# A change to a kernel

A Trainium2 kernel in raw Bass. Each change is traced through the code before it is run; then its result is given, and at the end why.

## The kernel

This version passes the check below. Parts that the changes do not touch are left out, as marked.

~~~python
from contextlib import ExitStack
import numpy as np
import concourse.bass as bass
from concourse import mybir
ALU = mybir.AluOpType
ACT = mybir.ActivationFunctionType
F32 = mybir.dt.float32
BF16 = mybir.dt.bfloat16
I32 = mybir.dt.int32
U32 = mybir.dt.uint32
AX_X = mybir.AxisListType.X
P = 128
B, T, C = 4, 2048, 256
H, L, DH = 16, 64, 16
KC = C // P
NTOK = B * T
NT = NTOK // P
TT = T // P
# ... lines 19 to 21 left out
BPS = T // BLK
EPS = 1e-5
HG = 4
NG = H // HG
NIT = B * NG
SLOT = 32
QB = 256
NJ = T // QB
COMBOS = [(0, 0), (0, 1), (1, 0), (1, 1), (0, 2), (2, 0)]
SROWS = 16 * len(COMBOS)
MROWS = 3
E, EZ, F = 8, 4, 512
ET = E + EZ
FC = F // P
# ... lines 36 to 41 left out
class Steps:
    def __init__(self, eng, sem):
        self.eng, self.sem, self.base, self.n = eng, sem, 0, 0
    def at(self, base):
        self.base, self.n = base, 0
    def mark(self, ins):
        self.n += 1
        ins.then_inc(self.sem, 1)
    def wait(self):
        self.eng.wait_ge(self.sem, self.base + self.n)
# ... lines 52 to 58 left out
def staged(eng, *stages):
    def turn(b, j):
        for lag, stage in stages:
            at = (b, j - lag) if j >= lag else (b - 1, j - lag + BPS)
            if not isinstance(b, int) or 0 <= at[0] < B:
                stage(*at)
    for j in range(BPS):
        turn(0, j)
    with eng.Fori(1, B) as b:
        for j in range(BPS):
            turn(b, j)
    for j in range(max(lag for lag, _ in stages)):
        turn(B, j)
def build(nc, a, out):
    d = {}
    with ExitStack() as ctx:
# ... lines 75 to 83 left out
        def sb(name, shape, dt=F32):
            return ctx.enter_context(nc.sbuf_tensor(name, shape, dt))
        ps = ctx.enter_context(nc.psum_tensor("ps", [P, 8, 512], F32))
# ... lines 87 to 120 left out
def setup(nc, a, k, wf, ps):
    with ExitStack() as ctx:
        def sb(name, shape, dt=F32):
            return ctx.enter_context(nc.sbuf_tensor(name, shape, dt))
        def sem(name):
            return ctx.enter_context(nc.semaphore(name))
# ... lines 127 to 138 left out
        ld_small, ld_down, ld_mod, up_zero, ld_up = (sem(f"s_{n}") for n in ("small", "down", "mod", "upz", "up"))
        sig_done, pe_unit, evac, dve_step = (sem(f"s_{n}") for n in ("sig", "pe", "evac", "dve"))
# ... lines 141 to 147 left out
        with nc.Block() as block:
# ... lines 149 to 173 left out
            def _(pe):
# ... lines 175 to 220 left out
                for x in range(3):
                    o = begin()
                    for c in range(KC):
                        for pair in range(H // 2):
                            at = c * C + 32 * pair
# ... lines 226 to 229 left out
            def _(dve):
# ... lines 231 to 239 left out
                dve.tensor_tensor(c_in[:, :], c_in[:, :], c_sig[:, :], ALU.mult).then_inc(dve_step, 1)
# ... lines 241 to 250 left out
                for b in range(B):
                    o = begin()
                    dve.tensor_copy(k["sbc"][:, b, 0, :], o[:, 0:C])
                    dve.tensor_scalar(k["sbc"][:, b, 1, :], o[:, C:2 * C], 1.0, None, ALU.add).then_inc(evac, 1)
# ... lines 255 to 260 left out
                dve.tensor_scalar(k["ca1"][:, :, :], k["mod"][:, 2:4, :], 1.0, None, ALU.add).then_inc(dve_step, 1)
                dve.tensor_scalar(g_sign[:, :, :, :], g_rows[:, :, :, :], 0.0, 2.0, ALU.is_ge, ALU.mult).then_inc(dve_step, 1)
                dve.wait_ge(dve_step, 4)
                dve.tensor_scalar(g_sign[:, :, :, :], g_sign[:, :, :, :], -1.0, None, ALU.add).then_inc(dve_step, 1)
                dve.wait_ge(dve_step, 5)
                dve.tensor_tensor(g_rows[:, :, :, :], g_rows[:, :, :, :], g_sign[:, :, :, :], ALU.mult).then_inc(dve_step, 1)
# ... lines 267 to 269 left out
                dve.tensor_tensor(g_rows[:, :, :, :], g_rows[:, :, :, :], g_sign[:, :, :, :], ALU.mult).then_inc(dve_step, 1)
                dve.wait_ge(dve_step, 8)
                dve.tensor_copy(k["gb"][:, :, :], g_rows[:, :, 1, :]).then_inc(dve_step, 1)
                for b in range(B):
                    for c in range(KC):
                        dve.tensor_tensor(k["wc"][:, b, c, :], wc_in[:, c, :], g_rows[:, b, 0, :],
                                          ALU.mult).then_inc(dve_step, 1)
def project(nc, a, d, k, wf, ps):
    with ExitStack() as ctx:
        def sb(name, shape, dt=F32):
            return ctx.enter_context(nc.sbuf_tensor(name, shape, dt))
        def sem(name):
            return ctx.enter_context(nc.semaphore("p_" + name))
        NM = H // 8
        X = range(2)
# ... lines 285 to 292 left out
        tab_ld, norm_step, std_done, hn_done, tr_done, ht_done, ones_done = (
            sem(n) for n in ("tab", "norm", "std", "hn", "tr", "ht", "ones"))
        qk_done, v_done, copy_done, vcopy_done, rope_step, cos_done, hi_done, mid_done, low_done = (
            sem(n) for n in ("qk", "v", "copy", "vcopy", "rope", "cos", "hi", "mid", "low"))
        x_ld = [sem(f"x{j}") for j in range(BPS)]
        st_parts = [sem(f"stp{j}") for j in range(2)]
        st_v = [sem(f"stv{j}") for j in range(2)]
# ... lines 300 to 302 left out
        NORM, ROPE = 3, 8
        hp, qk, vp = ps[:, 0:2, :], ps[:, 2:6, :], ps[:, 6:8, :]
        with nc.Block() as block:
            @block.sync
            def _(sp):
                sp.sem_inc(low_done, 4)
                sp.sem_inc(v_done, 2)
                sp.sem_inc(copy_done, 2)
                for s in (ht_done, vcopy_done, *st_parts, *st_v):
                    sp.sem_inc(s, 1)
                def load(b, j):
                    sp.dma_start(xin[:, j, :, :], x_v[bass.ds(b, 1), j].rearrange("o p j c -> (o p) j c")).then_inc(x_ld[j], 16)
# ... lines 315 to 345 left out
            def _(dve):
                dve.memset(vout[:, :, :, :, :], 1.0).then_inc(ones_done, 1)
                def norm(b, j):
# ... lines 349 to 358 left out
                def norm_end(b, j):
# ... lines 360 to 363 left out
                    for n in range(TPB):
                        ins = dve.tensor_scalar(xin[:, j, n, :], xin[:, j, n, :], mv[:, n, 0:1],
                                                rstd[:, n:n + 1], ALU.subtract, ALU.mult)
                    ins.then_inc(hn_done, 1)
                def rotate(b, j):
# ... lines 369 to 375 left out
                    for x in X:
                        dve.wait_ge(rope_step, ROPE * t + x + 1)
                        dve.tensor_tensor(rot[:, x], rot[:, x], wide(sin[:, None, tok:tok + BLK], 1, NM),
                                          ALU.mult).then_inc(rope_step, 1)
                def split(b, j):
                    t, par = BPS * b + j, j % 2
                    for x in X:
                        dve.wait_ge(rope_step, ROPE * t + x + 3)
                        dve.wait_ge(cos_done, 2 * t + x + 1)
                        dve.tensor_tensor(raw[:, par, x], raw[:, par, x], rot[:, x], ALU.add).then_inc(rope_step, 1)
# ... lines 386 to 388 left out
                staged(dve, (0, norm), (2, rotate), (0, norm_end), (2, split))
            @block.gpsimd
            def _(pool):
                pool.wait_ge(tab_ld, 32)
                def turn(b, j):
                    t, par, tok = BPS * b + j, j % 2, j * BLK
                    for x in X:
                        pool.wait_ge(rope_step, ROPE * t + x + 1)
                        pool.tensor_tensor(raw[:, par, x], raw[:, par, x], wide(cos[:, None, tok:tok + BLK], 1, NM),
                                           ALU.mult).then_inc(cos_done, 1)
# ... lines 399 to 404 left out
                staged(pool, (0, turn), (0, low))
            @block.scalar
            def _(act):
                act.wait_ge(ones_done, 1)
                def norm(b, j):
# ... lines 410 to 412 left out
                def modulate(b, j):
# ... lines 414 to 417 left out
                    for c in range(KC):
                        ins = act.activation(h_t[:, j % 2, c, :], hp[:, c, :], ACT.Identity, bias=k["mod"][:, c, bass.ds(b, 1)],
                                             scale=k["ca1"][:, c, bass.ds(b, 1)])
                    ins.then_inc(ht_done, 1)
                def copies(b, j):
                    t, par, n = BPS * b + j, j % 2, 2 * b + j // 2
                    for x in X:
                        act.wait_ge(qk_done, 2 * t + x + 1)
                        act.wait_ge(low_done, 2 * t + x + 1)
                        act.copy(raw[:, par, x], qk[:, NM * x:NM * (x + 1), :]).then_inc(copy_done, 1)
                    act.wait_ge(v_done, t + 3)
                    act.wait_ge(st_v[par], NV * n + 1)
                    act.copy(vout[:, par, :, :, 0:DH], vp.rearrange("p n (j h s) -> p (n j) h s", h=H, s=DH)).then_inc(vcopy_done, 1)
                def split(b, j):
                    t, par, n = BPS * b + j, j % 2, 2 * b + j // 2
                    for x in X:
                        act.wait_ge(rope_step, ROPE * t + x + 5)
                        act.wait_ge(st_parts[par], NPART * n + 1)
                        act.copy(parts[:, par, 0, x], raw[:, par, x]).then_inc(hi_done, 1)
                    for x in X:
                        act.wait_ge(rope_step, ROPE * t + x + 7)
                        act.copy(parts[:, par, 1, x], raw[:, par, x]).then_inc(mid_done, 1)
                staged(act, (0, norm), (1, modulate), (2, copies), (2, split))
            @block.tensor
            def _(pe):
# ... lines 443 to 466 left out
                staged(pe, (1, transposes), (2, products))
def attention(nc, d, k, ps):
    with ExitStack() as ctx:
        def sb(name, shape, dt=F32):
            return ctx.enter_context(nc.sbuf_tensor(name, shape, dt))
        def sem(name):
# ... lines 473 to 478 stand in the diff
        UNITS = [(i, g, c) for i in range(TT) for g in range(HG) for c in range(i // 4 + 1)]
        NUNIT = len(UNITS) + 2
        SPREAD = NS - 10
        cost = np.cumsum([min(512, P * (i + 1) - 512 * c) + 64 for i, _, c in UNITS])
        at_step = [[u for u in range(len(UNITS)) if min(int(cost[u] * SPREAD // cost[-1]), SPREAD - 1) == s] for s in range(NS)]
        MAX_STEP = SPREAD + 1
        NMAX = 9
        ks, qs = sb("ks", [P, R, HG, T], BF16), sb("qs", [P, R, HG, T], BF16)
        vs = sb("vs", [P, R, TT, HG * SLOT])
        probs = sb("probs", [P, NP, HG, QB])
        o_sb = sb("o_sb", [P, 2, QB])
        mxc, negm, res = sb("mxc", [P, HG, TT, 4]), sb("negm", [P, HG, TT]), sb("res", [P, HG, TT])
        mparts = sb("mparts", [P, MROWS, HG * TT], BF16)
        m_t = sb("m_t", [HG * TT, MROWS, P], BF16)
        zero = sb("zero", [P, 8 * C])
# ... lines 494 to 508 stand in the diff
                for r in range(R):
                    n = R * i + r
                    step((n + 1, (r + 1) % R), (n, r))
            step(None, (NIT - 1, (NIT - 1) % R))
# ... lines 513 to 519 stand in the diff
                sp.sem_inc(m_ld, 1)
                for r in range(2):
                    sp.sem_inc(o_st[r], 1)
                qv = d["q_parts"].rearrange("x b (g h) d t -> x (b g) d h t", h=HG)
                kv = d["k_parts"].rearrange("x b (g h) d t -> x (b g) d h t", h=HG)
                vv = d["v_ones"].rearrange("b g p j n -> (b g) p j n")
                ov = d["attn_t"].rearrange("b g p t -> (b g) p t")
                def load(n, r):
                    for m, (kp, qp) in enumerate(COMBOS):
                        sp.dma_start(ks[16 * m:16 * m + 16, r, :, :],
                                     kv[kp, bass.ds(n, 1)].rearrange("o d h t -> (o d) h t")).then_inc(ld[r], 16)
                        sp.dma_start(qs[16 * m:16 * m + 16, r, :, :],
                                     qv[qp, bass.ds(n, 1)].rearrange("o d h t -> (o d) h t")).then_inc(ld[r], 16)
                    sp.dma_start(vs[:, r, :, :], vv[bass.ds(n, 1)].rearrange("o p j n -> (o p) j n")).then_inc(ld[r], 16)
                def maxima(n, r):
                    sp.wait_ge(mt_done, n + 1)
                    for m in range(MROWS):
                        sp.dma_start(qs[SROWS + m:SROWS + m + 1, r, :, :].rearrange("o h (i t) -> o (h i) t", t=P),
                                     m_t[:, m, :]).then_inc(m_ld, 16)
                def step(a, b, more=True):
# ... lines 540 to 542 left out
                    for J in range(NJ):
                        if J == NJ - 1 and a is not None:
                            maxima(*a)
                        sp.wait_ge(o_done, NJ * n + J + 1 + 2)
                        sp.dma_start(ov[bass.ds(n, 1), :, J * QB:(J + 1) * QB].rearrange("o p t -> (o p) t"),
                                     o_sb[:, J % 2, :]).then_inc(o_st[J % 2], 16)
                    if more:
                        load(n + R, r)
                for n in range(R):
# ... lines 552 to 554 left out
                step((0, 0), None)
                full = (NIT - R) // R
                with sp.Fori(0, full) as i:
                    for r in range(R):
                        step((R * i + r + 1, (r + 1) % R), (R * i + r, r))
                for n in range(R * full, NIT):
                    step((n + 1, (n + 1) % R) if n + 1 < NIT else None, (n, n % R), n + R < NIT)
                for r in range(2):
# ... lines 563 to 568 stand in the diff
                with pool.Fori(0, NIT) as i:
                    pool.wait_ge(o_done, NJ * i + 2 + 1)
                    for rows in fills:
                        pool.dma_start(rows[bass.ds(i, 1)].rearrange("o p n -> (o p) n"), zero[:, :]).then_inc(zero_st, 16)
                for n, end in (("slot_x", NSLOT + 2 * P), ("slot_y", NSLOT + P)):
                    for at in range(FILL, end, P):
                        pool.dma_start(d[n][at:at + P, :], zero[:, 0:C]).then_inc(zero_st, 16)
                pool.wait_ge(zero_st, 16 * (2 * NIT + (NSLOT + 2 * P - FILL) // P + (NSLOT + P - FILL) // P))
            @block.tensor
            def _(pe):
                def unit(n, r, u):
# ... lines 580 to 586 stand in the diff
                    if diag:
                        ins = pe.matmul(o[:, w - P:w], k["identb"][:, :], k["mask_qk"][:, :], start=False, stop=True)
                    ins.then_inc(red_ready, 1)
                def max_rows(n, r):
                    for h in range(2):
                        u = len(UNITS) + h
# ... lines 593 to 599 stand in the diff
                def scores(n, r, s, heads):
                    J, j = STEPS[s]
                    lo = P if j == 2 * J + 1 else 0
                    if heads[0] == 0:
                        pe.wait_ge(exp_done, NS * n + s + 1)
                    for g in heads:
                        o = st_ps[:, s % 2, g, 0:QB - lo]
                        diag = j >= 2 * J
                        ins = pe.matmul(o, ks[0:SROWS + MROWS, r, g, j * P:(j + 1) * P],
                                        qs[0:SROWS + MROWS, r, g, J * QB + lo:(J + 1) * QB], start=True, stop=not diag)
                        if diag:
                            ins = pe.matmul(o[:, 0:P], k["identb"][:, :], k["mask_kq"][:, :], start=False, stop=True)
                    if heads[-1] == HG - 1:
                        ins.then_inc(st_ready, 1)
                def values(n, r, s):
# ... lines 615 to 624 stand in the diff
                    if isinstance(n, int):
                        pe.wait_ge(ld[r], LD * (n // R + 1))
                def step(a, b, count=None):
                    if a is not None:
                        pe.wait_ge(ld[a[1]], count)
                    if b is None:
                        for u in range(len(UNITS)):
# ... lines 632 to 634 left out
                    pe.wait_ge(m_ld, M_LD * n + M_LD + 1)
                    for s in range(NS):
# ... lines 637 to 641 left out
                        for u in units[1:2]:
                            unit(*a, u)
                        if s > 0:
                            values(n, r, s - 1)
                        for u in units[2:]:
                            unit(*a, u)
# ... lines 648 to 655 stand in the diff
                        step((n + 1, (r + 1) % R), (n, r), LD * i + LD * ((r + 1) // R + 1))
                step(None, (NIT - 1, (NIT - 1) % R))
            @block.scalar
            def _(act):
# ... lines 660 to 666 stand in the diff
                    n, r = b
                    for s in range(NS):
                        J, j = STEPS[s]
                        if s - 2 in LAST.values():
                            output(n, STEPS[s - 2][0])
                        w = P if j == 2 * J + 1 else QB
                        act.wait_ge(st_ready, NS * n + s + 1)
                        act.wait_ge(pv_done, NS * n + s + 1)
                        act.activation(probs[:, s % NP, :, 0:w], st_ps[:, s % 2, :, 0:w], ACT.Exp,
                                       scale=DH ** -0.5).then_inc(exp_done, 1)
                    output(n, NJ - 1)
# ... lines 678 to 700 stand in the diff
                    link(4, dve.tensor_tensor(res[:, :, :], negm[:, :, :], mp[:, 0], ALU.subtract))
                    link(5, dve.tensor_copy(mp[:, 1], res[:, :, :]))
                    link(6, dve.tensor_tensor(res[:, :, :], res[:, :, :], mp[:, 1], ALU.subtract))
                    link(7, dve.tensor_copy(mp[:, 2], res[:, :, :]))
                    dve.nop().then_inc(max_step, 2)
                def max_rows(n):
                    dve.wait_ge(m_ld, M_LD * n + 1)
                    for h in range(2):
                        u = len(UNITS) + h
# ... lines 710 to 718 stand in the diff
                        for u in range(len(UNITS)):
                            unit(a[0], u)
                        maxima(a[0])
                        return max_rows(a[0])
                    n, r = b
                    for s in range(NS):
# ... lines 725 to 731 left out
                iterations(dve, step)
def route(nc, a, d, k, r, ps):
    with ExitStack() as ctx:
        def sb(name, shape, dt=F32):
            return ctx.enter_context(nc.sbuf_tensor(name, shape, dt))
        def sem(name):
            return ctx.enter_context(nc.semaphore("r_" + name))
# ... lines 739 to 746 left out
        o_ld, x_ld = [sem(f"o{j}") for j in range(2)], [sem(f"x{j}") for j in range(BPS)]
        ta_done, rc_step, tb_done, yt_done, out_done = (sem(n) for n in ("ta", "rc", "tb", "yt", "out"))
        norm_step, std_done, hn_done, mod_step, tc_done, ht_done, h2c_done, lg_done, top_step = (
            sem(n) for n in ("norm", "std", "hn", "mod", "tc", "ht", "h2c", "lg", "top"))
        x_st = [sem(f"xs{j}") for j in range(2)]
        pa, pb, pc, pd = ps[:, 0:2, :], ps[:, 2:4, :], ps[:, 4:6, :], ps[:, 6:8, :]
# ... lines 753 to 756 left out
        NORM, TOP = 4, 5
        x_v = a["L0_attn_x"].rearrange("b (n j p) c -> b n p j c", p=P, j=TPB)
        m_v = d["x_mid"].rearrange("(b n j p) c -> b n p j c", p=P, j=TPB, n=BPS)
        with nc.Block() as block:
            @block.sync
            def _(sp):
                sp.sem_inc(ta_done, 2 * TPB)
                sp.sem_inc(rc_step, 2 * 2)
                sp.sem_inc(mod_step, 1)
                sp.sem_inc(tc_done, 2)
                sp.sem_inc(h2c_done, 2)
                sp.sem_inc(norm_step, BPS * NORM)
                for s in (yt_done, top_step, x_st[0], x_st[1]):
                    sp.sem_inc(s, 1)
                def load(b, j):
                    par, t = j % 2, BPS * b + j
                    sp.wait_ge(ta_done, TPB * t + TPB)
                    sp.dma_start(o_t[:, par, :, :], d["attn_t"][bass.ds(b, 1), :, :, j * BLK:(j + 1) * BLK].rearrange(
                        "o g p t -> (o p) g t")).then_inc(o_ld[par], 16)
                    sp.wait_ge(norm_step, NORM * t + 1)
                    sp.dma_start(x_in[:, j, :, :], x_v[bass.ds(b, 1), j].rearrange("o p j c -> (o p) j c")).then_inc(x_ld[j], 16)
                def store(b, j):
# ... lines 779 to 781 left out
                    sp.dma_start(m_v[bass.ds(b, 1), j].rearrange("o p j c -> (o p) j c"), x_mid[:, par, :, :]).then_inc(x_st[par], 16)
                staged(sp, (0, load), (2, store))
# ... lines 784 to 786 left out
            def _(pe):
                def attended(b, j):
# ... lines 789 to 795 left out
                def turned(b, j):
# ... lines 797 to 803 left out
                def output(b, j):
# ... lines 805 to 807 left out
                    for n in range(TPB):
                        for c in range(KC):
                            ins = pe.matmul(pc4[:, n, :], y_t[:, n, c, :], k["wc"][:, bass.ds(b, 1), c, :].rearrange("p o n -> p (o n)"),
                                            start=(c == 0), stop=(c == KC - 1))
                    ins.then_inc(out_done, 1)
                def normed(b, j):
# ... lines 814 to 818 left out
                            ins = pe.transpose(pd4[:, n, c, :], h2s[:, j % 2, n, c * P:(c + 1) * P], k["ident"][:, :])
                    ins.then_inc(tc_done, 1)
                def logits(b, j):
                    t = BPS * b + j
                    pe.wait_ge(ht_done, t + 1)
                    for n in range(TPB):
# ... lines 825 to 831 stand in the diff
                    t, par = BPS * b + j, j % 2
                    for n in range(TPB):
                        q = 2 * (TPB * t + n) + 4
                        src = pa[:, n % 2, :].rearrange("p (h s) -> p h s", s=SLOT)
                        dve.wait_ge(ta_done, TPB * t + n + 1 + 2 * TPB)
                        if n == 0:
# ... lines 838 to 840 left out
                        dve.tensor_tensor(yn[:, n, :].rearrange("p (h s) -> p h s", s=DH), src[:, :, 0:DH],
                                          wide(rc[:, n, :, None], 2, DH), ALU.mult).then_inc(rc_step, 1)
                def residual(b, j):
                    t, par = BPS * b + j, j % 2
                    at = NORM * (t + BPS)
# ... lines 846 to 848 left out
                    dve.tensor_tensor(x_mid[:, par, :, :], pc4, x_in[:, j, :, :], ALU.add).then_inc(norm_step, 1)
                    dve.wait_ge(norm_step, at + 1)
# ... lines 851 to 853 left out
                    dve.wait_ge(norm_step, at + 2)
# ... lines 855 to 858 left out
                def norm(b, j):
                    t, par = BPS * b + j, j % 2
                    at = NORM * (t + BPS)
                    dve.wait_ge(std_done, t + 1)
                    dve.reciprocal(rstd[:, :], std[:, :]).then_inc(norm_step, 1)
                    dve.wait_ge(norm_step, at + 4)
                    dve.wait_ge(mod_step, 2 * t + 1)
                    for n in range(TPB):
                        ins = dve.tensor_scalar(hn[:, n, :], x_mid[:, par, n, :], mv[:, n, 0:1], rstd[:, n:n + 1],
                                                ALU.subtract, ALU.mult)
                    ins.then_inc(hn_done, 1)
                def top2(b, j):
                    t = BPS * b + j
                    at = TOP * t + 1
                    dve.wait_ge(lg_done, t + 1)
                    dve.tensor_tensor(lg[:, :, :], pl, wide(k["bias"][:, None, :], 1, TPB), ALU.add).then_inc(top_step, 1)
                    dve.wait_ge(top_step, at + 1)
# ... lines 876 to 879 left out
                    dve.wait_ge(top_step, at + 2)
                    apart(dve)
                    for n in range(TPB):
                        ins = dve.max_index(topi[:, n, :], top[:, n, :], lg[:, n, :])
                    ins.then_inc(top_step, 1)
                    dve.wait_ge(top_step, at + 3)
# ... lines 886 to 892 stand in the diff
                    t = BPS * b + j
                    act.wait_ge(tb_done, t + 1)
                    if not isinstance(b, int) or b + j > 0:
                        act.wait_ge(out_done, t)
                    act.copy(y_t[:, :, :, :], pb4).then_inc(yt_done, 1)
                def deviation(b, j):
                    t = BPS * b + j
                    act.wait_ge(norm_step, NORM * (t + BPS) + 3)
                    act.activation(std[:, :], mv[:, :, 1], ACT.Sqrt, bias=k["eps"][:, :]).then_inc(std_done, 1)
                def keep(b, j):
                    t = BPS * b + j
                    act.wait_ge(mod_step, 2 * t + 2 + 1)
                    act.copy(r["h2"][:, bass.ds(TPB * t, TPB), :], h2s[:, j % 2, :, :]).then_inc(h2c_done, 1)
                def normed(b, j):
# ... lines 907 to 913 stand in the diff
                    t, o = BPS * b + j, h2s[:, j % 2, :, :]
                    pool.wait_ge(hn_done, t + 1)
                    pool.wait_ge(tc_done, t + 1)
                    pool.wait_ge(h2c_done, t + 1)
                    apart(pool)
                    pool.tensor_tensor(o, hn[:, :, :], wide(k["sbc"][:, bass.ds(b, 1), 1, :], 1, TPB), ALU.mult).then_inc(mod_step, 1)
                    pool.wait_ge(mod_step, 2 * t + 1 + 1)
                    apart(pool)
                    pool.tensor_tensor(o, o, wide(k["sbc"][:, bass.ds(b, 1), 0, :], 1, TPB), ALU.add).then_inc(mod_step, 1)
                staged(pool, (0, modulate))
def place(nc, a, d, k, r, w, ps):
    with ExitStack() as ctx:
        def sb(name, shape, dt=F32):
            return ctx.enter_context(nc.sbuf_tensor(name, shape, dt))
        def sem(name):
            return ctx.enter_context(nc.semaphore("l_" + name))
# ... lines 930 to 938 left out
        c_ld, step, w_dif, w_sig, cnt_mm, pos_done, scat, tr_done, tr_copy = (
            sem(n) for n in ("c", "step", "dif", "sig", "cnt", "pos", "scat", "tr", "trc"))
        w_ld = [sem(f"w{j}") for j in range(2)]
        NW = 2 * E
        with nc.Block() as block:
            @block.sync
            def _(sp):
                sp.sem_inc(tr_done, 4)
                sp.sem_inc(tr_copy, 2)
# ... lines 948 to 951 left out
                with sp.Fori(0, E) as e:
                    sp.wait_ge(tr_done, 4 * e + 2)
                    sp.dma_start(w_in[:, 0, :].rearrange("p (f c) -> p f c", f=FC),
                                 w1_v[bass.ds(e, 1)].rearrange("o p f c -> (o p) f c")).then_inc(w_ld[0], 16)
                    sp.wait_ge(tr_done, 4 * e + 4)
                    sp.dma_start(w_in[:, 1, :].rearrange("p (c f) -> p c f", c=KC),
                                 w2_v[bass.ds(e, 1)].rearrange("o p c f -> (o p) c f")).then_inc(w_ld[1], 16)
            @block.tensor
            def _(pe):
                pe.wait_ge(c_ld, 16 * len(consts))
                pe.wait_ge(step, 5)
                pe.matmul(ps[:, 0, :], consts["tri"][:, :], ohs[:, :, :].rearrange("p t e -> p (t e)"), start=True, stop=True)
                pe.matmul(ps[:, 1, :], consts["ones"][:, :], ohs[:, :, :].rearrange("p t e -> p (t e)"),
                          start=True, stop=True).then_inc(cnt_mm, 1)
                with pe.Fori(0, E) as e:
                    for half in range(4):
# ... lines 968 to 971 left out
                        for q in range(4):
                            at = (q * KC + h) * P if m == 0 else ((q % 2) * FC + 2 * h + q // 2) * P
                            ins = pe.transpose(ps[:, 2 + half % 2, q * P:(q + 1) * P], w_in[:, m, at:at + P], k["ident"][:, :])
                        ins.then_inc(tr_done, 1)
            @block.scalar
            def _(act):
                act.wait_ge(w_dif, 1)
                act.activation(r["w12"][:, :, 0], dif[:, :], ACT.Sigmoid)
                act.activation(r["w12"][:, :, 1], dif[:, :], ACT.Sigmoid, scale=-1.0).then_inc(w_sig, 1)
                with act.Fori(0, E) as e:
                    for half in range(4):
                        m, h = half // 2, half % 2
                        act.wait_ge(tr_done, 4 * e + half + 1 + 4)
                        src = ps[:, 2 + half % 2, :]
                        if m == 0:
                            dst = w["w1t"][:, bass.ds(e, 1), h, :].rearrange("p o f -> p (o f)")
                        else:
                            dst = w["w2t"][:, bass.ds(e, 1), 2 * h:2 * h + 2, :].rearrange("p o f c -> p (o f c)")
                        act.copy(dst, src).then_inc(tr_copy, 1)
            @block.vector
            def _(dve):
                s = Steps(dve, step)
                dve.wait_ge(c_ld, 16 * len(consts))
                dve.tensor_tensor(dif[:, :], r["top2"][:, :, 0], r["top2"][:, :, 1], ALU.subtract).then_inc(w_dif, 1)
# ... lines 996 to 999 left out
                s.link(dve.tensor_tensor(ohs[:, :, :], oh[:, 0, :, 0:E], oh[:, 1, :, 0:E], ALU.add))
                s.link(dve.memset(base[:, :], 0.0))
                for c in range(2):
                    s.link(dve.tensor_reduce(zero[:, c, :], oh[:, c, :, E:ET], AX_X, ALU.add))
                dve.wait_ge(w_sig, 1)
                s.link(dve.tensor_tensor(r["wz"][:, :], zero[:, 0, :], r["w12"][:, :, 0], ALU.mult))
                s.link(dve.tensor_tensor(wtmp[:, :], zero[:, 1, :], r["w12"][:, :, 1], ALU.mult))
                s.link(dve.tensor_tensor(r["wz"][:, :], r["wz"][:, :], wtmp[:, :], ALU.add))
                dve.wait_ge(cnt_mm, 1)
                s.link(dve.tensor_copy(rank[:, :, :], ps[:, 0, :]))
                s.link(dve.tensor_copy(cum[:, 0, :, :], ps[:, 1, :]))
                s.link(dve.tensor_tensor(rank[:, :, :], rank[:, :, :], cum[:, 0, :, :], ALU.subtract))
                src, sh = 0, 1
                while sh < NT:
                    s.mark(dve.tensor_copy(cum[:, 1 - src, 0:sh, :], cum[:, src, 0:sh, :]))
                    s.link(dve.tensor_tensor(cum[:, 1 - src, sh:, :], cum[:, src, sh:, :], cum[:, src, 0:NT - sh, :], ALU.add))
                    src, sh = 1 - src, 2 * sh
                s.link(dve.tensor_tensor(rank[:, :, :], rank[:, :, :], cum[:, src, :, :], ALU.add))
                s.link(dve.tensor_scalar(cnt[:, :], cum[:, src, NT - 1, :], float(P - 1), None, ALU.add))
# ... lines 1019 to 1021 left out
                for e in range(1, E):
                    s.link(dve.tensor_tensor(base[:, e:e + 1], base[:, e - 1:e], cnt[:, e - 1:e], ALU.add))
                s.link(dve.tensor_tensor(tend[:, :], base[:, :], cnt[:, :], ALU.add))
                s.link(dve.tensor_scalar(cnt[:, 0:1], tend[:, E - 1:E], 1.0, None, ALU.add))
                s.link(dve.tensor_copy(w["npair"][:, :], cnt[:, 0:1]))
                s.link(dve.tensor_scalar(w["npair"][:, :], w["npair"][:, :], 1, None, ALU.arith_shift_right))
                s.link(dve.tensor_scalar(base[:, :], base[:, :], float(P), None, ALU.mult))
                s.link(dve.tensor_tensor(rank[:, :, :], rank[:, :, :], wide(base[:, None, :], 1, NT), ALU.add))
                for c in range(2):
                    s.link(dve.tensor_tensor(sel[:, :, :], rank[:, :, :], oh[:, c, :, 0:E], ALU.mult))
                    s.link(dve.tensor_reduce(posf[:, :], sel[:, :, :], AX_X, ALU.add))
                    s.link(dve.scalar_tensor_tensor(wtmp[:, :], consts["spare"][:, :], float(c), zero[:, c, :], ALU.add, ALU.mult))
# ... lines 1034 to 1044 left out
            def _(pool):
                for c in range(2):
                    pool.wait_ge(pos_done, c + 1)
                    for t in range(NT):
                        pool.indirect_dma_start(d["slot_x"][:, :], bass.IndirectOffsetOnAxis(ap=r["pos"][c][:, t:t + 1], axis=0),
                                                r["h2"][:, t, :], None).then_inc(scat, 16)
                pool.wait_ge(scat, 16 * 2 * NT)
def experts(nc, d, k, w, ps):
    with ExitStack() as ctx:
        def sb(name, shape, dt=F32):
            return ctx.enter_context(nc.sbuf_tensor(name, shape, dt))
        def sem(name):
            return ctx.enter_context(nc.semaphore("e_" + name))
# ... lines 1058 to 1060 left out
        x_ld, y_st = [sem(f"x{j}") for j in range(2)], [sem(f"y{j}") for j in range(2)]
        tx_done, xt_done, w1_done, up_done, silu_done, down_done, y_done = (
            sem(n) for n in ("tx", "xt", "w1", "up", "silu", "down", "y"))
        px, ph, py = ps[:, 0, :], ps[:, 1:3, :], ps[:, 3:5, :]
# ... lines 1065 to 1074 left out
        with nc.Block() as block:
            @block.sync
            def _(sp):
                sp.sem_inc(y_done, 2)
                for q in range(2):
                    sp.sem_inc(y_st[q], 1)
                def load(t, q):
                    sp.dma_start(xs[:, q, :], xv[bass.ds(t, 1)].rearrange("o p c -> (o p) c")).then_inc(x_ld[q], 16)
# ... lines 1083 to 1089 left out
            def _(pe):
# ... lines 1091 to 1103 left out
                def down(t, q):
                    e = pe.value_load(w["eid"][0:1, bass.ds(t, 1)], min_val=0, max_val=E - 1)
                    pe.wait_ge(silu_done, t + 1)
                    pe.wait_ge(y_done, t + 1)
                    for f in range(FC):
                        ins = pe.matmul(py[:, q, 0:C], h_t[:, q, f, :], w["w2t"][:, bass.ds(e, 1), f, :].rearrange("p o c -> p (o c)"),
# ... lines 1110 to 1120 left out
            def _(act):
# ... lines 1122 to 1124 left out
                def body(t, q, i):
                    silu(t + 1, 1 - q)
                    act.wait_ge(y_done, t + 1 + 2)
                    act.dma_start(yv[bass.ds(t, 1)].rearrange("o p c -> (o p) c"), ys[:, q, :]).then_inc(y_st[q], 16)
# ... lines 1129 to 1134 left out
            def _(dve):
# ... lines 1136 to 1138 left out
                def copy_w1(t, q):
                    e = dve.value_load(w["eid"][0:1, bass.ds(t, 1)], min_val=0, max_val=E - 1)
                    dve.tensor_copy(w1_at[:, q, :, :], w["w1t"][:, bass.ds(e, 1), :, :].rearrange("p o c f -> p (o c) f")).then_inc(w1_done, 1)
# ... lines 1142 to 1151 left out
def combine(nc, d, k, r, out):
    with ExitStack() as ctx:
        def sb(name, shape, dt=F32):
            return ctx.enter_context(nc.sbuf_tensor(name, shape, dt))
        def sem(name):
            return ctx.enter_context(nc.semaphore("c_" + name))
        R = 4
        G = 2 * R
        y = sb("y_in", [P, 2, G, C])
        xm, acc = sb("xm", [P, 2, R, C]), sb("acc", [P, 2, R, C])
        g_ld = [[sem(f"g{c}{q}") for q in range(G)] for c in range(2)]
        x_ld, o_st = [sem(f"x{q}") for q in range(2)], [sem(f"o{q}") for q in range(2)]
        used, step, done = sem("used"), sem("step"), sem("done")
        NGRP = NT // R
        ACC = 3
        xv = d["x_mid"].rearrange("(n j p) c -> n p j c", p=P, j=R)
        ov = out.rearrange("b (n j p) c -> (b n) p j c", p=P, j=R)
        with nc.Block() as block:
            @block.gpsimd
            def _(pool):
                for t in range(NT):
                    if t >= G:
                        pool.wait_ge(used, t - G + 1)
                    for c in range(2):
                        pool.indirect_dma_start(y[:, c, t % G, :], None, d["slot_y"][:, :],
                                                bass.IndirectOffsetOnAxis(ap=r["gpos"][c][:, t:t + 1], axis=0)).then_inc(g_ld[c][t % G], 16)
            @block.sync
            def _(sp):
                def load(n, q):
                    sp.dma_start(xm[:, q, :, :], xv[bass.ds(n, 1)].rearrange("o p j c -> (o p) j c")).then_inc(x_ld[q], 16)
                def store(n, q):
                    sp.wait_ge(done, n + 1)
                    sp.dma_start(ov[bass.ds(n, 1)].rearrange("o p j c -> (o p) j c"), acc[:, q, :, :]).then_inc(o_st[q], 16)
                for q in range(2):
                    sp.sem_inc(o_st[q], 1)
# ... lines 1187 to 1195 left out
            @block.vector
            def _(dve):
                GPS = NGRP // B
                with dve.Fori(0, B) as b:
                    for j in range(GPS):
                        g, q, i = GPS * b + j, j % 2, GPS // 2 * b + j // 2
# ... lines 1202 to 1219 stand in the diff
                        dve.wait_ge(x_ld[q], 16 * i + 16)
                        dve.tensor_tensor(acc[:, q, :, :], acc[:, q, :, :], xm[:, q, :, :], ALU.add).then_inc(done, 1)
_INS = ["L0_attn_x", "L0_attn_Wq_down", "L0_attn_Wk_down", "L0_attn_Wv_down", "L0_attn_Wq_up_c", "L0_attn_Wq_up_e",
        "L0_attn_Wk_up_c", "L0_attn_Wk_up_e", "L0_attn_Wv_up", "L0_attn_Wc", "L0_ffn_gate_w", "L0_ffn_expert_bias",
        "L0_ffn_w1", "L0_ffn_w2", "L0_c", "L0_wmod"]
def constants():
# ... lines 1226 to 1236 left out
    return {
        "ident": eye, "mask_qk": above, "mask_kq": above.T.copy(),
        "cos": np.tile(cos.T, (P // DH, 1)).copy(), "sin": np.tile(sin.T, (P // DH, 1)).copy(),
# ... lines 1240 to 1257 left out
~~~

## The check

Each version is built for the chip and then run in the instruction-level simulator with its race detector on. The run must end, and the outputs must be finite and agree with the reference within bounds. A version can fail by a data race, a semaphore race, a deadlock, NaN or inf, wrong values, a read of memory that it has not written, or a refusal by the build. The simulator fills memory that was never written with NaN and refuses most reads of bytes that still belong to an earlier tile.

## Change 1, to the kernel above

~~~diff
--- before.py
+++ after.py
@@ -473,6 +473,7 @@
             return ctx.enter_context(nc.semaphore("a_" + name))
         R = 3
         NP = 3
+        NR = 3
         STEPS = [(J, j) for J in range(NJ) for j in range(QB // P * (J + 1))]
         NS = len(STEPS)
         LAST = {J: max(s for s, (JJ, _) in enumerate(STEPS) if JJ == J) for J in range(NJ)}
@@ -494,15 +495,15 @@
         FILL = NIT * 8 * P
         assert FILL <= NSLOT
         ld = [sem(f"ld{r}") for r in range(R)]
-        m_ld, init_done, red_ready, red_done, max_step, mt_done = (
-            sem(n) for n in ("mld", "init", "redr", "redd", "max", "mt"))
+        m_ld, init_done, pool_init, red_ready, red_done, max_step, mt_done = (
+            sem(n) for n in ("mld", "init", "pinit", "redr", "redd", "max", "mt"))
         st_ready, exp_done, pv_done, o_done, zero_set, zero_st = (sem(n) for n in ("str", "exp", "pv", "o", "zset", "zst"))
         o_st = [sem(f"ost{r}") for r in range(2)]
         LD = 16 * (2 * len(COMBOS) + 1)
         M_LD = 16 * MROWS
         st_ps = ps[:, 0:4, :].rearrange("p (u n) (g q) -> p u (n g) q", u=2, g=2)
-        red_ps, o_ps = ps[:, 4:6, :], ps[:, 6:8, :]
-        assert NS % 2 == 0 and NS % NP == 0 and NUNIT % 2 == 0 and NIT % R == 1
+        red_ps, o_ps = ps[:, 4:4 + NR, :], ps[:, 7, 0:QB]
+        assert NS % 2 == 0 and NS % NP == 0 and NUNIT % NR == 0 and NIT % R == 1
         def iterations(eng, step):
             step((0, 0), None)
             with eng.Fori(0, NIT // R) as i:
@@ -513,7 +514,7 @@
         with nc.Block() as block:
             @block.sync
             def _(sp):
-                sp.sem_inc(red_done, 2)
+                sp.sem_inc(red_done, NR)
                 sp.sem_inc(exp_done, 2)
                 sp.sem_inc(pv_done, NP)
                 sp.sem_inc(o_done, 2)
@@ -563,6 +564,9 @@
                     sp.wait_ge(o_st[r], 16 * NIT * NJ // 2 + 1)
             @block.gpsimd
             def _(pool):
+                for r in range(1, R):
+                    pool.memset(ks[SROWS:SROWS + MROWS, r, :, :], 1.0).then_inc(pool_init, 1)
+                    pool.wait_ge(pool_init, r)
                 pool.memset(zero[:, :], 0.0).then_inc(zero_set, 1)
                 pool.wait_ge(zero_set, 1)
                 fills = [d[n][0:FILL, :].rearrange("(n p r) c -> n p (r c)", p=P, r=8) for n in ("slot_x", "slot_y")]
@@ -580,7 +584,7 @@
                     i, g, c = UNITS[u]
                     w = min(512, P * (i + 1) - 512 * c)
                     diag = c == i // 4
-                    o = red_ps[:, u % 2, 0:w]
+                    o = red_ps[:, u % NR, 0:w]
                     pe.wait_ge(red_done, NUNIT * n + u + 1)
                     ins = pe.matmul(o, qs[0:SROWS, r, g, i * P:(i + 1) * P], ks[0:SROWS, r, g, 512 * c:512 * c + w],
                                     start=True, stop=not diag)
@@ -593,7 +597,7 @@
                         pe.wait_ge(max_step, NMAX * n + NMAX)
                         pe.wait_ge(red_done, NUNIT * n + u + 1)
                         apart(pe)
-                        o = red_ps[0:HG * TT, u % 2, :].bitcast(BF16)
+                        o = red_ps[0:HG * TT, u % NR, :].bitcast(BF16)
                         for m in range(2 if h == 0 else 1):
                             ins = pe.transpose(o[:, m * P:(m + 1) * P], mparts[:, 2 * h + m, :], k["identb"][:, :])
                         ins.then_inc(red_ready, 1)
@@ -615,10 +619,10 @@
                     J, j = STEPS[s]
                     lo = P if j == 2 * J + 1 else 0
                     if j == 0:
-                        pe.wait_ge(o_done, NJ * n + J + 1)
+                        pe.wait_ge(o_done, NJ * n + J + 2)
                     pe.wait_ge(exp_done, NS * n + s + 1 + 2)
                     for g in range(HG):
-                        ins = pe.matmul(o_ps[SLOT * g:SLOT * (g + 1), J % 2, lo:QB], vs[:, r, j, SLOT * g:SLOT * (g + 1)],
+                        ins = pe.matmul(o_ps[SLOT * g:SLOT * (g + 1), lo:QB], vs[:, r, j, SLOT * g:SLOT * (g + 1)],
                                         probs[:, s % NP, g, 0:QB - lo], start=(j == 0), stop=(s == LAST[J]))
                     ins.then_inc(pv_done, 1)
                 def loaded(n, r):
@@ -648,8 +652,9 @@
                         if s == MAX_STEP and a is not None:
                             max_rows(*a)
                     values(n, r, NS - 1)
-                pe.wait_ge(init_done, 2)
+                pe.wait_ge(init_done, 1)
                 step((0, 0), None, LD)
+                pe.wait_ge(pool_init, 2)
                 with pe.Fori(0, NIT // R) as i:
                     for r in range(R):
                         n = R * i + r
@@ -660,7 +665,7 @@
                 def output(n, J):
                     act.wait_ge(pv_done, NS * n + LAST[J] + 1 + NP)
                     act.wait_ge(o_st[J % 2], 16 * (NJ // 2 * n + J // 2) + 1)
-                    act.copy(o_sb[:, J % 2, :], o_ps[:, J % 2, 0:QB]).then_inc(o_done, 1)
+                    act.copy(o_sb[:, J % 2, :], o_ps).then_inc(o_done, 1)
                 def step(a, b):
                     if b is None:
                         return
@@ -678,23 +683,21 @@
                 iterations(act, step)
             @block.vector
             def _(dve):
-                dve.memset(mxc[:, :, :, :], -3e38)
-                for r in range(R):
-                    ins = dve.memset(ks[SROWS:SROWS + MROWS, r, :, :], 1.0)
-                ins.then_inc(init_done, 2)
-                dve.wait_ge(init_done, 2)
+                dve.memset(ks[SROWS:SROWS + MROWS, 0, :, :], 1.0)
+                dve.memset(mxc[:, :, :, :], -3e38).then_inc(init_done, 1)
+                dve.wait_ge(init_done, 1)
                 def unit(n, u):
                     i, g, c = UNITS[u]
                     w = min(512, P * (i + 1) - 512 * c)
                     dve.wait_ge(red_ready, NUNIT * n + u + 1)
-                    dve.tensor_reduce(mxc[:, g, i, c:c + 1], red_ps[:, u % 2, 0:w], AX_X, ALU.max).then_inc(red_done, 1)
+                    dve.tensor_reduce(mxc[:, g, i, c:c + 1], red_ps[:, u % NR, 0:w], AX_X, ALU.max).then_inc(red_done, 1)
                 def maxima(n):
                     at = NMAX * n
                     def link(q, ins):
                         ins.then_inc(max_step, 1)
                         dve.wait_ge(max_step, at + q)
                     mp = mparts[:, :, :].rearrange("p m (g i) -> p m g i", g=HG)
-                    dve.wait_ge(red_done, NUNIT * n + len(UNITS) + 2)
+                    dve.wait_ge(red_done, NUNIT * n + len(UNITS) + NR)
                     link(1, dve.tensor_reduce(negm[:, :, :], mxc[:, :, :, :], AX_X, ALU.max))
                     link(2, dve.tensor_scalar(negm[:, :, :], negm[:, :, :], -1.0, None, ALU.mult))
                     link(3, dve.tensor_copy(mp[:, 0], negm[:, :, :]))
@@ -710,9 +713,9 @@
                         w = 2 - h
                         dve.wait_ge(red_ready, NUNIT * n + u + 1)
                         ins = dve.tensor_copy(m_t[:, 2 * h:2 * h + w, :],
-                                              red_ps[0:HG * TT, u % 2, :].bitcast(BF16)[:, 0:w * P])
+                                              red_ps[0:HG * TT, u % NR, :].bitcast(BF16)[:, 0:w * P])
                         ins.then_inc(red_done, 1)
-                    dve.wait_ge(red_done, NUNIT * n + NUNIT + 2)
+                    dve.wait_ge(red_done, NUNIT * n + NUNIT + NR)
                     dve.nop().then_inc(mt_done, 1)
                 def step(a, b):
                     if b is None:
@@ -825,7 +828,7 @@
                         for c in range(KC):
                             ins = pe.matmul(pl[:, n, :], h2_t[:, n, c, :], k["gate"][:, c, :], start=(c == 0), stop=(c == KC - 1))
                     ins.then_inc(lg_done, 1)
-                staged(pe, (0, attended), (2, normed), (0, turned), (2, logits), (0, output))
+                staged(pe, (1, output), (0, attended), (3, normed), (0, turned), (3, logits))
             @block.vector
             def _(dve):
                 def normalise(b, j):
@@ -886,7 +889,7 @@
                     dve.tensor_copy(r["top2"][:, bass.ds(TPB * t, TPB), :], top[:, :, 0:2]).then_inc(top_step, 1)
                     dve.tensor_copy(r["idx2"][:, bass.ds(TPB * t, TPB), :], topi[:, :, 0:2]).then_inc(top_step, 1)
                     dve.wait_ge(top_step, at + 5)
-                staged(dve, (1, residual), (0, normalise), (1, norm), (2, top2))
+                staged(dve, (0, normalise), (1, residual), (1, norm), (3, top2))
             @block.scalar
             def _(act):
                 def turned(b, j):
@@ -907,7 +910,7 @@
                     t = BPS * b + j
                     act.wait_ge(tc_done, t + 1 + 2)
                     act.copy(h2_t[:, :, :, :], pd4).then_inc(ht_done, 1)
-                staged(act, (2, normed), (1, deviation), (0, turned), (1, keep))
+                staged(act, (2, keep), (3, normed), (0, turned), (1, deviation))
             @block.gpsimd
             def _(pool):
                 def modulate(b, j):
@@ -1202,18 +1205,23 @@
                         at = (ACC * R + 1) * g
                         dve.wait_ge(o_st[q], 16 * i + 1)
                         for n in range(R):
-                            o, t, m = acc[:, q, n, :], R * g + n, R * q + n
+                            m = R * q + n
                             dve.wait_ge(g_ld[0][m], 16 * i + 16)
-                            dve.tensor_scalar(o, y[:, 0, m, :], r["w12"][:, bass.ds(t, 1), 0], None, ALU.mult).then_inc(step, 1)
-                            dve.wait_ge(step, at + 3 * n + 1)
+                            dve.tensor_scalar(acc[:, q, n, :], y[:, 0, m, :], r["w12"][:, bass.ds(R * g + n, 1), 0], None,
+                                              ALU.mult).then_inc(step, 1)
+                        for n in range(R):
+                            o, m = acc[:, q, n, :], R * q + n
+                            dve.wait_ge(step, at + n + 1)
                             dve.wait_ge(g_ld[1][m], 16 * i + 16)
-                            dve.scalar_tensor_tensor(o, y[:, 1, m, :], r["w12"][:, bass.ds(t, 1), 1], o, ALU.mult,
+                            dve.scalar_tensor_tensor(o, y[:, 1, m, :], r["w12"][:, bass.ds(R * g + n, 1), 1], o, ALU.mult,
                                                      ALU.add).then_inc(step, 1)
-                            dve.wait_ge(step, at + 3 * n + 2)
-                            dve.scalar_tensor_tensor(o, r["h2"][:, bass.ds(t, 1), :].rearrange("p o c -> p (o c)"),
-                                                     r["wz"][:, bass.ds(t, 1)], o, ALU.mult, ALU.add).then_inc(step, 1)
-                            dve.wait_ge(step, at + 3 * n + 3)
+                        for n in range(R):
+                            o = acc[:, q, n, :]
+                            dve.wait_ge(step, at + R + n + 1)
                             dve.nop().then_inc(used, 1)
+                            dve.scalar_tensor_tensor(o, r["h2"][:, bass.ds(R * g + n, 1), :].rearrange("p o c -> p (o c)"),
+                                                     r["wz"][:, bass.ds(R * g + n, 1)], o, ALU.mult, ALU.add).then_inc(step, 1)
+                        dve.wait_ge(step, at + ACC * R)
                         gb = wide(k["gb"][:, bass.ds(b, 1), :], 1, R)
                         dve.tensor_tensor(acc[:, q, :, :], acc[:, q, :, :], gb, ALU.mult).then_inc(step, 1)
                         dve.wait_ge(step, at + ACC * R + 1)
~~~

### Trace

1. Hunks in the diff's order.
 - Attention constants: `NR = 3`; new semaphore `pool_init`; `red_ps` goes from banks 4-5 to 4-6; `o_ps` goes from banks 6-7 to bank 7, columns 0:256; the assert uses `NUNIT % NR`.
 - sync: `red_done` is pre-incremented by NR.
 - gpsimd: memsets of `ks[96:99, 1..2]` on `pool_init`.
 - `unit` and `max_rows` on tensor and vector: `u % NR`.
 - `values`: `o_done` threshold raised by one, and no `J % 2` in `o_ps`.
 - tensor: `init_done` 1, then `pool_init` 2 after the first step.
 - `output`: copies `o_ps`.
 - vector: memsets of `ks[.., 0]` and `mxc` with one increment; two `+ NR` waits.
 - route: new stage orders and lags on tensor, vector and scalar.
 - combine: three passes over n in place of one chain, with new `step` thresholds and an earlier `used`.

2. Constants. STEPS holds the sum of 2(J+1) for J=0..7, so NS = 72. UNITS holds 4·4·(1+2+3+4) = 160, so NUNIT = 162. 72 % 3 = 0, 162 % 3 = 0 and NIT = 16 gives 16 % 3 = 1, so the assert holds.

3. Reduction banks. Unit u of pass n waits `red_done >= 162n+u+1`, with 3 pre-incremented. Unit 0 passes at once, unit 3 (bank 4 again) needs 4, meaning unit 0 is reduced. At u=160 (bank 5) the threshold 161 means units 0..157 are read, and 157 % 3 = 1 is the last user of that bank. u=161 uses bank 6, and the next pass starts at bank 4 since 162 % 3 = 0. The last user of bank 4 is unit 159, already covered by `max_rows` waiting for `max_step`. `maxima` waits 162n+163, which is all 160 reductions; the final wait 162n+165 is all 162. Every pre-increment has its matching constant.

4. Does the single output bank let a new group overwrite an unread one? `values` at j==0 waits `o_done >= 8n+J+2`; with 2 pre-incremented that is 8n+J copies finished, every earlier output. The first matmul of a group has lo = 0 and `start=True`. Four heads write quadrants 32g..32g+31, and the Trainium skill (PSUM) puts the zero region at bank × written quadrants, so one head's start clears no other head's bits. ACT's copy waits `pv_done >= 72n+LAST[J]+1+3`, so it reads a closed group. No two engines are on bank 7 together.

5. Does that stricter wait close a cycle? Take L = LAST[J]. PE at step L+2 issues scores(L+2), which needs exp(L), then values(L+1), which needs output(J). ACT runs exp(L+1), then output(J) at its step L+2 before exp(L+2). exp(L+1) needs scores(L+1) and values(L-2); output(J) needs values(L). All of these were issued by PE step L+1. `o_st` for output(J) needs the store of J-2, which SP issues on its own `o_done` threshold. At the pass boundary, output(n,7) follows exp(71) and needs values(71), issued after PE's loop; the next pass's values(0) comes after it. SP's `maxima` before store 7 needs `mt_done`, fed by PE `max_rows` at step 63, which needs output(6), made at ACT step 57. Output 7 needs the store of J=5, ahead of `maxima`. No cycle.

6. Ones rows. Who writes `ks[96:99]` before the first `scores`? r=0: DVE memset, then the `mxc` memset carrying the increment. VectorE is a strict FIFO by the Trainium skill (PSUM), and PE waits `init_done` 1. r=1,2: gpsimd, each memset followed by its own wait, and PE waits 2 before the Fori. The earlier step only runs `unit` with `ks[0:SROWS, 0]` and `max_rows`, touching no ones rows of r=1,2. The DMA loads write rows 0..95, disjoint. Pool writing SBUF is legal. `mxc` is waited by DVE itself through `init_done`. Closed. Whether omitted lines name `init_done` is not visible.

7. Route, PE order. Before: attended(t), normed(t-2), turned(t), logits(t-2), output(t). After: output(t-1), attended(t), normed(t-3), turned(t), logits(t-3). Apart from the extra lag of normed and logits this is the same sequence rotated. The epilogue runs max lag = 3 turns. With the visible bank shapes giving TPB = 4 and BPS = 4, turns (B,0..2) cover output(15) and normed(13..15). The other engines' smaller maxima have their own epilogues: DVE 3, ACT 3.

8. Route, deadlock. In turn i:
 - DVE normalise(i) needs attended(i), behind output(i-1), which needs ACT turned(i-1) and residual(i-2), both of turn i-1.
 - residual(i-1) needs output(i-1), first on PE.
 - ACT keep(i-2) needs modulate(i-2), which needs norm(i-2) (DVE turn i-1), `tc_done >= t+1`, that is normed(i-4) (PE turn i-1), and keep(i-4).
 - ACT normed(i-3) needs PE normed(i-3); ACT turned(i) needs PE turned(i) and `out_done` i, which is output(i-1).
 - deviation(i-1) needs residual(i-1); norm(i-1) needs it and modulate(i-2).
 - top2(i-3) needs logits(i-3), which needs ACT normed(i-3).
 Each need is earlier in turn i or in an earlier turn. No cycle.

9. Route, buffer lifetimes under the longer lag. `h2s` has two halves; modulate(t) waits for normed(t-2) and keep(t-2) by count, independent of lag. `h2_t`: ACT normed(t) waits the transposes of t, which PE runs after logits(t-1). `std` and `mv`: residual(t+1) follows norm(t) on DVE, and norm(t) waited `std_done`. `y_t`: the `out_done` wait. The `pl` definition and normed's own waits are left out; eight banks are all taken, so `pl` shares one. logits(t) waits only `ht_done`, which fits the `pd` banks, and the single pre-increment of `top_step` fits a count per t rather than per turn. The lines shown give no lag-dependent count.

10. Combine. Each group adds 4+4+4+1 = 13 to `step`, matching `at = 13g`. Group 0: the first pass makes 1..4; the second waits 1,2,3,4 for its own n; the third waits 5..8; then 12, and the product by `gb` makes 13, waited as `at + ACC*R + 1`. Could another increment meet wait n+1? All come from one in-order DVE queue, so the count names a particular instruction. In-place `o` is always waited before re-reading.

11. `used` now precedes the h2 term. That term reads `h2`, `wz` and `o`, not `y`; the wait `at+R+n+1` covers both `y` reads of slot m, so the gather of t+8 cannot overrun. `g_ld` waits of 16i+16 with i = g//2 keep the same counts; the gather refilling m needs `used`, which follows both waits. The first pass needs four gathers, and the pool needs only `used` up to 4g-4 for them. `acc[:, q]` is guarded by `o_st`. Closed.

12. Weighing. No fault was met. The riskiest access is the matmul with `start=(j == 0)` into the one remaining bank 7, closed by `pe.wait_ge(o_done, NJ * n + J + 2)`; next is normed at lag 3, closed as far as shown by counts in t. The remaining doubt is the omitted route waits. The forecast is a pass.

Verdict before the run: it passes the check (chance of passing: 87 in 100).

### Result

The version passed the check.

## Why change 1 passed

A near version failed with a data race:

~~~text
RaceCondition: Serialization hazard (Pool instruction with Q7 core 0 writing SBUF partitions 96-111 then Pool instruction with Q7 core 6 writing SBUF partitions 96-111): the earlier instruction is Pool instruction #71 and engine Pool is only synchronized with Pool instructions through #69 when the current instruction issues; two Q7 cores both reading, or both writing, the same 16 SBUF partitions at the same time can corrupt data and hang the Pool engine (seen on trn2 hardware). Make the Pool engine wait for the earlier instruction's completion before it issues the current one.
Earlier instruction:
[cut]
~~~

From that version to this one (the hunks that bear on the fault; 4 others are left out):

~~~diff
--- before.py
+++ after.py
@@ -496,6 +496,6 @@
         assert FILL <= NSLOT
         ld = [sem(f"ld{r}") for r in range(R)]
-        m_ld, init_done, red_ready, red_done, max_step, mt_done = (
-            sem(n) for n in ("mld", "init", "redr", "redd", "max", "mt"))
+        m_ld, init_done, pool_init, red_ready, red_done, max_step, mt_done = (
+            sem(n) for n in ("mld", "init", "pinit", "redr", "redd", "max", "mt"))
         st_ready, exp_done, pv_done, o_done, zero_set, zero_st = (sem(n) for n in ("str", "exp", "pv", "o", "zset", "zst"))
         o_st = [sem(f"ost{r}") for r in range(2)]
@@ -566,6 +566,6 @@
             def _(pool):
                 for r in range(1, R):
-                    ins = pool.memset(ks[SROWS:SROWS + MROWS, r, :, :], 1.0)
-                ins.then_inc(init_done, 1)
+                    pool.memset(ks[SROWS:SROWS + MROWS, r, :, :], 1.0).then_inc(pool_init, 1)
+                    pool.wait_ge(pool_init, r)
                 pool.memset(zero[:, :], 0.0).then_inc(zero_set, 1)
                 pool.wait_ge(zero_set, 1)
@@ -653,7 +653,7 @@
                             max_rows(*a)
                     values(n, r, NS - 1)
-                pe.wait_ge(init_done, 2)
+                pe.wait_ge(init_done, 1)
                 step((0, 0), None, LD)
-                pe.wait_ge(init_done, 3)
+                pe.wait_ge(pool_init, 2)
                 with pe.Fori(0, NIT // R) as i:
                     for r in range(R):
~~~

The place most likely to break is the new Pool start-up code. `pool.memset(ks[SROWS:SROWS + MROWS, r, :, :], 1.0)` starts at partition 96 (16·6), so core 0, counted from the operand's start, writes partitions from 96. The next `pool.memset(zero[:, :], 0.0)` starts at 0, so core 6 covers 96 to 111. Different cores thus write the same 16-partition group, though into different tensors.

In this version each `ks` memset carries `.then_inc(pool_init, 1)`, followed by `pool.wait_ge(pool_init, r)`: 1 for r=1, 2 for r=2. Both are complete before `zero` is written.

The near version put `ins.then_inc(init_done, 1)` on the last `ks` memset only, and Pool waited on nothing before `zero`. Its message names core 0, then core 6, on partitions 96-111, with #71 unsynchronized and sync only through #69; #71 is likely the r=2 memset and the later one the `zero` memset.

The deciding rule is the message's. The Trainium skill (GPSIMD) supports it: consecutive Pool instructions are no barrier between cores. Four other hunks that separate the versions are not printed; the message names only two Pool instructions, and the printed hunks put a completion wait between them. Harm from the near version on a chip is not run.

The trace in hindsight. The forecast was right. Step 6 decided the deciding place only in part: it noted "each memset followed by its own wait", the line that matters, but tested it for who writes the ones rows, not for cores 0 and 6 meeting on partitions 96-111; "Closed" came without that risk. Step 12 ranked bank 7 riskiest.

Step 7 is false in "smaller maxima": PE, DVE and ACT all have largest lag 3.

The counts in steps 2 to 5 and 8, 10 and 11 recount as stated: 72, 162, 163, 165, 13. Steps 7 and 9 rested on left-out shapes and on `pl`'s unseen definition. The pass settles, in the simulator only, the open doubts over the omitted route waits and other uses of `init_done`.

To carry over. When initial fills move to Pool, map each operand's start partition to its cores: consecutive memsets starting at different partitions need a completion wait between them if different cores cover the same 16 partitions, even in different tensors.
